# A change to a kernel

A Trainium2 kernel in Tile. Each change is traced through the code before it is run; then its result is given, and at the end why.

## The inputs

From the reference program:

~~~python
kernel_name = 'mk_gnn_preln_d1_gnn_r8_851e41'
_drawn_inputs = setup_inputs
def setup_inputs(seed: int=0):
    np.random.seed(seed)
    _w = jnp.asarray
    def _rec_inputs():
        import jax
        import jax.numpy as jnp
        _gk = jax.random.key(seed)
        x = -0.000202 + 1 * jax.random.normal(jax.random.fold_in(_gk, 1), (12500, 128), jnp.float32)
        src = jax.random.randint(jax.random.fold_in(_gk, 2), (200000,), 0, 12500, jnp.int32)
        dst = jnp.minimum((12500 * jax.random.uniform(jax.random.fold_in(_gk, 3), (200000,)) ** 2.0).astype(jnp.int32), 99999)
        _o = jnp.argsort(dst, stable=True)
        src = src[_o]
        dst = dst[_o]
        edge_attr_64 = 0.000155561 + 1.00019 * jax.random.normal(jax.random.fold_in(_gk, 11), (200000, 64), jnp.float32)
        return (x, src, dst, edge_attr_64)
    x, src, dst, edge_attr_64 = _rec_inputs()
    def _L0_gnn_setup():
        import jax, jax.numpy as jnp
        import numpy as np
        N_NODES, N_EDGES = (6250, 75000)
        NODE_DIM, EDGE_DIM = (128, 64)
        H, HD = (4, 32)
        key = jax.random.key(seed)
        k = jax.random.split(key, 6)
        node_features = jax.random.normal(k[0], (N_NODES, NODE_DIM), jnp.float32)
        edge_indices = jax.random.randint(k[1], (2, N_EDGES), 0, N_NODES, jnp.int32)
        edge_features = jax.random.normal(k[2], (N_EDGES, EDGE_DIM), jnp.float32)
        W_node = jax.random.normal(k[3], (H * HD, NODE_DIM), jnp.float32) / np.sqrt(NODE_DIM).astype(np.float32)
        W_edge = jax.random.normal(k[4], (H * HD, EDGE_DIM), jnp.float32) / np.sqrt(EDGE_DIM).astype(np.float32)
        a = jax.random.normal(k[5], (H, 3 * HD), jnp.float32)
        return {'node_features': node_features, 'edge_indices': edge_indices, 'edge_features': edge_features, 'W_node': W_node, 'W_edge': W_edge, 'a': a}
    _L0_gnn_all = _L0_gnn_setup()
    _L0_gnn_in = {k: v for k, v in _L0_gnn_all.items() if k in ('W_node', 'W_edge', 'a')}
    del _L0_gnn_all
    return {'x': x, 'src': src, 'dst': dst, 'edge_attr_64': edge_attr_64, 'L0_gnn_W_node': _L0_gnn_in['W_node'], 'L0_gnn_W_edge': _L0_gnn_in['W_edge'], 'L0_gnn_a': _L0_gnn_in['a']}
def setup_inputs(seed=0):
    import zlib
    import numpy as np
    out = dict(_drawn_inputs(seed))
    spreads = {}
    factors = {}
    for name, (base, spread) in spreads.items():
        noise = np.random.default_rng([zlib.crc32(name.encode()), seed]).standard_normal(out[name].shape)
        drawn = base * np.exp(spread * noise) if base else spread * noise
        out[name] = jnp.asarray(drawn.astype(out[name].dtype))
    for name, factor in factors.items():
        out[name] = (out[name] * factor).astype(out[name].dtype)
    return out
~~~

## The kernel

This version passes the check below. Parts that the changes do not touch are left out, as marked.

~~~python
from contextlib import ExitStack
import concourse.bass as bass
import concourse.tile as tile
from concourse import mybir
from concourse.masks import make_identity
from concourse._compat import with_exitstack
F32 = mybir.dt.float32
BF16 = mybir.dt.bfloat16
I32 = mybir.dt.int32
AF = mybir.ActivationFunctionType
OP = mybir.AluOpType
AX = mybir.AxisListType
P = 128
H, HD = 4, 32
HW = HD + 1
D = H * HD
EPS = 1e-5
SLOPE = 0.2
LN2 = 0.6931471805599453
R_CNT, R_SRC, ROW = H * HW, H * HW + 1, H * HW + 5
J = 4
GE = J * P
NE = GE - 1
WIN = 96
SPAN = 80
QG = 4
SBG = 16
PIECES = 3
SIDE = PIECES * H
NODE_T = 9
AT_ONCE = 4
RAW, MORE = 4, 2
QUADS = 8
ROWS_FROM, ROWS_AHEAD = 6, 9
BEHIND_COUNT, BEHIND_SUMS, LOADED = 5, 1, 12
SETS = max(NODE_T, QG * J)
PAD = 1 << 20
def blocks(total, step):
    return [(i, min(step, total - i)) for i in range(0, total, step)]
@with_exitstack
def kernel_body(
    ctx: ExitStack,
    tc: tile.TileContext,
    x: bass.AP,
    src: bass.AP,
    src_by_edge: bass.AP,
    dst: bass.AP,
    dst_by_edge: bass.AP,
    dst_rows: bass.AP,
    dst_ends: bass.AP,
    edge_t: bass.AP,
    w_node: bass.AP,
    w_node_t: bass.AP,
    w_edge2: bass.AP,
    a_cols: bass.AP,
    out: bass.AP,
    N: int,
    E: int,
):
    nc = tc.nc
    NP = x.shape[0]
    G = dst_rows.shape[0]
    NT = NP // P
    assert NT * P == NP >= N + WIN and x.shape[1] == D == P
    consts = ctx.enter_context(tc.tile_pool(name="consts", bufs=1))
    dram = ctx.enter_context(tc.tile_pool(name="dram", bufs=1, space=bass.MemoryType.DRAM))
    table = dram.tile([NP, ROW], F32, name="table")
    side = dram.tile([NP, SIDE], BF16, name="side")
    ident = consts.tile([P, P], F32, name="ident")
    make_identity(nc, ident)
    eps = consts.tile([P, 1], F32, name="eps")
    nc.vector.memset(eps, EPS)
    part = consts.tile([P, 1], F32, name="part")
    nc.gpsimd.iota(part, pattern=[[0, 1]], base=0, channel_multiplier=1,
                   allow_small_or_imprecise_dtypes=True)
    lane = consts.tile([P, SPAN], F32, name="lane")
    nc.gpsimd.iota(lane, pattern=[[1, SPAN]], base=0, channel_multiplier=0,
                   allow_small_or_imprecise_dtypes=True)
    ones = consts.tile([P, P], F32, name="ones")
    nc.vector.memset(ones, 1.0)
    srci = consts.tile([P, G, J], I32, name="srci")
    slot = consts.tile([P, G, J], F32, name="slot")
    node_at = consts.tile([P, G], F32, name="node_at")
    is_last = consts.tile([P, G, J], BF16, name="is_last")
    base_row = consts.tile([1, G], I32, name="base_row")
    base_side = consts.tile([1, G], I32, name="base_side")
    cont = consts.tile([1, G], F32, name="cont")
    thru = consts.tile([1, G], F32, name="thru")
    flag = consts.tile([1, 1], I32, name="flag")
    quads = blocks(G, QG)
    nq = len(quads)
    raw = RAW
    assert raw == 4 < nq and MORE < quads[raw][1]
    g_raw = quads[raw][0] + MORE
    raws = lambda q: quads[q][1] if q < raw else MORE if q == raw else 0
    ga_all = consts.tile([P, QUADS, QG, J, ROW], F32, name="ga")
    GA, GATHERED = {}, set()
    whole = lambda g: E - g * NE + 1 >= GE
    by_row = [ROWS_FROM + ROWS_AHEAD - -(k + 1) * P // ((BEHIND_COUNT + BEHIND_SUMS) * QG) for k in range(nq)]
    by_row = [q for q in by_row if q < nq and quads[q][1] == QG and whole(quads[q][0] + QG - 1)]
    is_by_row = lambda q, i, j: q in by_row and (i, j) == (QG - 1, J - 1)
    def gather(q, rows, width, lo, hi):
        g0, m = quads[q]
        ga = GA[q] = ga_all[:, q % QUADS]
        for i in range(lo, hi):
            n = -(-min(E - (g0 + i) * NE + 1, GE) // P)
            if n < J:
                nc.vector.memset(ga[:, i, n:, :], 0.0)
            for j in range(n):
                if is_by_row(q, i, j):
                    continue
                nc.gpsimd.indirect_dma_start(
                    out=ga[:, i, j, 0:width], out_offset=None, in_=rows,
                    in_offset=bass.IndirectOffsetOnAxis(ap=srci[:, g0 + i, j:j + 1], axis=0))
    def held_gather(q, i, rows, width):
        nc.vector.memset(ga_all[0:1, q % QUADS, i, 0, 0:1], 0.0)
        gather(q, rows, width, i, i + 1)
    def together(*steps):
        steps = list(steps)
        while steps:
            steps = [st for st in steps if next(st, steps) is not steps]
    by_tile = lambda d, t0, T: d.rearrange("(p t) c -> p t c", p=P)[:, t0:t0 + T, :]
    with tc.manual_schedule():
        nc.sync.dma_start(srci[:, :g_raw], src_by_edge[:, :g_raw])
        GATHERED.update(range(raw))
        early = [(q, i) for q in range(raw + 1) for i in range(raws(q))]
        for _ in range(AT_ONCE):
            q, i = early.pop(0)
            gather(q, x, D, i, i + 1)
        n_early = len(early)
        def gather_early():
            q, i = early.pop(0)
            held_gather(q, i, x, D)
        wcat = consts.tile([P, ROW], F32, name="wcat")
        heads_of = lambda t: t[:, 0:H * HW].rearrange("p (h w) -> p h w", w=HW)
        wblk = consts.tile([P, 2 * H], F32, name="wblk")
        with tc.tile_pool(name="prep", bufs=1) as prep, tc.tile_pool(
            name="prep_ps", bufs=1, space=bass.MemoryType.PSUM
        ) as prep_ps:
            wn = prep.tile([P, D], F32, name="wn")
            nc.scalar.dma_start(wn, w_node)
            we = prep.tile([P, P], F32, name="we")
            nc.scalar.dma_start(we, w_edge2)
            ab = prep.tile([P, 3, H], F32, name="ab")
            nc.scalar.dma_start(ab, a_cols)
            nc.vector.memset(wcat, 0.0)
            nc.scalar.dma_start(heads_of(wcat)[:, :, 0:HD],
                                w_node_t.rearrange("p (h d) -> p h d", d=HD))
            ws_ps = prep_ps.tile([P, 2, H], F32, name="ws_ps")
            nc.tensor.matmul(ws_ps, wn, ab[:, 0:2, :], start=True, stop=True)
            we_ps = prep_ps.tile([P, H], F32, name="we_ps")
            nc.tensor.matmul(we_ps, we, ab[:, 2, :], start=True, stop=True)
            nc.vector.tensor_copy(wcat[:, R_SRC:R_SRC + H], ws_ps[:, 0, :])
            nc.vector.tensor_copy(heads_of(wcat)[:, :, HD], ws_ps[:, 1, :])
            nc.vector.memset(wblk, 0.0)
            half = P // 2
            nc.vector.tensor_copy(wblk[0:half, 0:H], we_ps[0:half, :])
            nc.vector.tensor_copy(wblk[half:P, H:2 * H], we_ps[half:P, :])
        def statistics(pool, rows, T):
            assert nc.vector.BN_STATS_DIM == 6
            stats = pool.tile([P, SETS, 6], F32, name="stats")
            for t in range(T):
                nc.vector.bn_stats(stats[:, t, :], rows[:, t, :])
                if t % 3 == 2 or t == T - 1:
                    yield
            two = stats[:, :T, :].rearrange("p t (o k) -> p t o k", k=3)
            both = pool.tile([P, SETS, 2], F32, name="both")
            nc.vector.tensor_tensor(both[:, :T, :], two[:, :, 0, 1:3], two[:, :, 1, 1:3], op=OP.add)
            apart = pool.tile([P, SETS], F32, name="apart")
            nc.vector.tensor_tensor(apart[:, :T], two[:, :, 0, 1], two[:, :, 1, 1], op=OP.subtract)
            nc.vector.scalar_tensor_tensor(apart[:, :T], apart[:, :T], D / 4, apart[:, :T],
                                           op0=OP.mult, op1=OP.mult)
            nc.vector.tensor_tensor(apart[:, :T], apart[:, :T], both[:, :T, 1], op=OP.add)
            rstd = pool.tile([P, SETS], F32, name="rstd")
            nc.scalar.activation(rstd[:, :T], apart[:, :T], AF.Sqrt, bias=eps, scale=1 / D)
            nc.vector.reciprocal(rstd[:, :T], rstd[:, :T])
            shift = pool.tile([P, SETS], F32, name="shift")
            nc.vector.scalar_tensor_tensor(shift[:, :T], both[:, :T, 0], -0.5, rstd[:, :T],
                                           op0=OP.mult, op1=OP.mult)
            return rstd, shift
        def scaled(to, rows, T, rstd, shift):
            for t in range(T):
                nc.scalar.activation(to[:, t, :], rows[:, t, :], AF.Relu,
                                     bias=shift[:, t:t + 1], scale=rstd[:, t:t + 1])
                if t % 3 == 2 or t == T - 1:
                    yield
        RAWS = {}
        def gathered_inputs(q):
            return GA[q][:, :raws(q)].rearrange("p g j r -> p (g j) r")[:, :, 0:D]
        def raw_statistics(pool, q):
            RAWS[q] = yield from statistics(pool, gathered_inputs(q), raws(q) * J)
        def raw_scaled(q):
            rows = gathered_inputs(q)
            yield from scaled(rows, rows, raws(q) * J, *RAWS.pop(q))
        def several(n, *steps):
            k = 0
            for st in steps:
                for _ in st:
                    k += 1
                    if k % n == 0:
                        yield
        def converted(q, psum, turn_pool, copy):
# ... lines 203 to 205 left out
            def turned_over(i):
                hT_ps = psum.tile([P, 512], F32, name="acc")
                hT_ps = hT_ps.rearrange("p (j e) -> p j e", j=J)
                for j in range(J):
                    nc.tensor.transpose(hT_ps[:, j, :], ga[:, i, j, 0:D], ident)
                hT = turn_pool.tile([P, J, P], F32, name="hT_e", bufs=2)
                copy(hT, hT_ps)
                made.append(hT)
            turned_over(0)
            for i in range(m):
# ... lines 216 to 218 left out
                for k in range(J // 2):
                    row_ps = psum.tile([P, 512], F32, name="acc")
                    row_ps = row_ps.rearrange("p (j e) -> p j e", j=2)
                    for j in range(2):
                        nc.tensor.matmul(row_ps[:, j, :ROW], made[i][:, 2 * k + j, :],
                                         wcat, start=True, stop=True)
                    nc.scalar.copy(ga[:, i, 2 * k:2 * k + 2, :], row_ps[:, :, :ROW])
            rows = ga[:, :m].rearrange("p g j r -> p (g j) r")
            nc.scalar.copy(
# ... lines 228 to 231 left out
        stay = ctx.enter_context(tc.tile_pool(name="stay", bufs=1))
        raw_pool = ctx.enter_context(tc.tile_pool(name="raw", bufs=2))
        load = ctx.enter_context(tc.tile_pool(name="load", bufs=3))
        EA, DB, PW = {}, {}, {}
        first = stay.tile([1, G], F32, name="first")
        last = stay.tile([1, G], F32, name="last")
        def fetch_features(q):
            g0, m = quads[q]
            ea = EA[q] = load.tile([P, QG, 2, P], F32, name="ea")
            nc.sync.dma_start(ea[:, :m], edge_t[:, g0:g0 + m])
        def fetch_targets(q):
            g0, m = quads[q]
            db = DB[q] = load.tile([SPAN, QG, GE], I32, name="db", bufs=2)
            nc.sync.dma_start(db[:, :m, :], dst.rearrange("(g e) -> g e", e=GE)[g0:g0 + m]
                              .unsqueeze(0).to_broadcast([SPAN, m, GE]))
        with tc.tile_pool(name="node", bufs=2) as node, tc.tile_pool(
            name="node_ps", bufs=2, space=bass.MemoryType.PSUM
        ) as node_ps, tc.tile_pool(name="index", bufs=1) as index, tc.tile_pool(
            name="index_ps", bufs=1, space=bass.MemoryType.PSUM
        ) as index_ps:
            di = index.tile([P, G, J], I32, name="di")
            ends_i = index.tile([1, 2, G], I32, name="ends_i")
# ... lines 254 to 256 left out
            def indexed():
                own = index.tile([1, G], F32, name="own")
# ... lines 259 to 272 left out
                for k, of in enumerate((first, last)):
                    w = index_ps.tile([P, G], F32, name=f"wide{k}")
# ... lines 275 to 293 left out
            XT, HN, MV = {}, {}, {}
            tgt = node.tile([P, NT, H], F32, name="tgt", bufs=1)
            def load_nodes(b):
                if b < len(sets):
                    t0, T = sets[b]
                    XT[b] = node.tile([P, NODE_T, D], F32, name="xt", bufs=5)
                    nc.sync.dma_start(XT[b][:, :T, :], by_tile(x, t0, T))
            def node_statistics(b):
                if b < len(sets):
                    MV[b] = yield from statistics(node, XT[b], sets[b][1])
            def node_scaled(b):
                if b < len(sets):
                    HN[b] = node.tile([P, NODE_T, D], F32, name="hn", bufs=2)
                    yield from scaled(HN[b], XT.pop(b), sets[b][1], *MV.pop(b))
            waiting = []
            def turn_nodes(b, t1, m, row):
                hT_ps = node_ps.tile([P, 512], F32, name="hT_ps")
                hT_ps = hT_ps[:, 0:3 * P].rearrange("p (t e) -> p t e", e=P)
                for t in range(m):
                    nc.tensor.transpose(hT_ps[:, t, :], HN[b][:, t1 + t, :], ident)
                hT = node.tile([P, 3, P], F32, name="hT")
                nc.vector.tensor_copy(hT[:, :m, :], hT_ps[:, :m, :])
                waiting.append((b, t1, m, hT, row))
            def node_values():
                b, t1, m, hT, row = waiting.pop(0)
                row_ps = node_ps.tile([P, 512], F32, name="row_ps")
                row_ps = row_ps[:, 0:3 * 160].rearrange("p (t r) -> p t r", r=160)
                for t in range(m):
                    nc.tensor.matmul(row_ps[:, t, :ROW], hT[:, t, :], wcat, start=True, stop=True)
                nc.scalar.copy(row[:, t1:t1 + m, :], row_ps[:, :m, :ROW])
                t0, T = sets[b]
                if t1 + m < T:
# ... lines 326 to 329 left out
                nc.vector.memset(row[:, :T, R_CNT:R_CNT + 1], 1.0)
                nc.sync.dma_start(by_tile(table, t0, T), row[:, :T, :])
            def pieces():
                tp = node.tile([P, NT, PIECES, H], BF16, name="tp", bufs=1)
                for k in range(PIECES):
                    nc.vector.tensor_copy(tp[:, :, k, :], tgt)
                    if k < PIECES - 1:
                        nc.vector.tensor_tensor(tgt, tgt, tp[:, :, k, :], op=OP.subtract)
                nc.sync.dma_start(side.rearrange("(p t) c -> p (t c)", p=P),
                                  tp.rearrange("p t k h -> p (t k h)"))
# ... lines 340 to 346 left out
            for b, (t0, T) in enumerate(sets):
                load_nodes(b + 4)
                if b >= len(sets) - 3 and b - len(sets) + 3 < min(2, nq):
                    fetch_features(b - len(sets) + 3)
                    fetch_targets(b - len(sets) + 3)
                row = node.tile([P, NODE_T, ROW], F32, name="row")
                later = node_statistics(b + 2)
                soon = node_scaled(b + 1)
                for t1, m in blocks(T, 3):
# ... lines 356 to 359 left out
                    next(soon, None)
                    while n_early - len(early) < min(step * n_early // steps + 1, n_early):
                        gather_early()
                    step += 1
# ... lines 364 to 372 left out
            together(norm_raw)
    per = SBG // QG
    ends = [2, 2], [3, 3, 2, 2, 2, 2]
    amid = max(nq - sum(ends[0]) - sum(ends[1]), 0)
    supers = []
    for m in ends[0] + [n for _, n in blocks(amid, per)] + ends[1]:
        q0 = sum(supers[-1]) if supers else 0
        supers += [(q0, min(m, nq - q0))] if q0 < nq else []
    of_quad = {q: s for s, (q0, m) in enumerate(supers) for q in range(q0, q0 + m)}
    assert sorted(of_quad) == list(range(nq))
    with tc.tile_pool(name="work", bufs=2) as work, \
            tc.tile_pool(name="turned", bufs=1) as turned, \
            tc.tile_pool(name="ps", bufs=1, space=bass.MemoryType.PSUM) as ps:
        XW, LG, AT, U, DR = {}, {}, {}, {}, {}
        const_ps = ps.tile([P, SPAN + G + QG * H], F32, name="const_ps")
# ... lines 388 to 391 left out
        tops = consts.tile([1, H, len(supers) + 1], F32, name="tops")
        nc.vector.memset(tops, 0.0)
        def groups(s):
            q0, m = supers[s]
            g0 = quads[q0][0]
            return g0, quads[q0 + m - 1][0] + quads[q0 + m - 1][1] - g0
        U8 = mybir.dt.uint8
        def windows(of, size, g, n, engine=mybir.EngineType.SP):
            return nc.values_load_multi_w_load_instructions(
                of[0:1, g:g + n], engines=[engine], min_val=0, max_val=(N - 1) * size,
                skip_runtime_bounds_check_because="a node's row")[1]
        as_bytes = lambda d: d.bitcast(U8)
        rows_at = lambda d, at, size, n=SPAN: as_bytes(d.rearrange("n c -> (n c)"))[
            bass.ds(at, n * size)].rearrange("(n c) -> n c", c=size)
        due = {"weights": [], "inputs": [], "results": []}
        def issue(*kinds, all_of=False):
            for kind in kinds:
                for _ in range(len(due[kind]) if all_of else min(1, len(due[kind]))):
                    nc.sync.dma_start(*due[kind].pop(0))
        def fetch_windows(q):
            g0, m = quads[q]
            pw = PW[q] = load.tile([SPAN, QG, SIDE], BF16, name="pw")
            at = windows(base_side, 2 * SIDE, g0, m)
            due["weights"] += [(as_bytes(pw[:, i, :]), rows_at(side, at[i], 2 * SIDE))
                               for i in range(m)]
        ROWS = {}
        def fetch_inputs(q):
            g0, m = quads[q]
            xw = XW[q] = work.tile([SPAN, QG, D], F32, name="xw", bufs=4)
            at = ROWS[q] = windows(base_row, 4 * D, g0, m)
            due["inputs"] += [(as_bytes(xw[:, i, :]), rows_at(x, at[i], 4 * D)) for i in range(m)]
        def fetch(q):
            if q not in EA:
                fetch_features(q)
            fetch_windows(q)
            if q not in GATHERED:
                GATHERED.add(q)
                gather(q, table, ROW, raws(q), quads[q][1])
        def fetch_rows(s):
            g0, m = groups(s)
            dr = DR[s] = turned.tile([SBG * H, NE + 2], I32, name="dr", bufs=2)
            nc.sync.dma_start(dr[0:H * m, :],
                              dst_rows[g0:g0 + m, :].unsqueeze(0).to_broadcast([H, m, NE + 2]))
        def open_logits(q):
            if q == supers[of_quad[q]][0]:
                fetch_rows(of_quad[q])
            if q + 2 < nq:
                fetch(q + 2)
            AT[q] = work.tile([SPAN, QG, GE], BF16, name="at")
            LG[q] = ps.tile([P, QG, J, PIECES, H], F32, name="lg")
        def logits(q, i):
            g0, m = quads[q]
            if i >= m:
                return
            ea, db, at, lg = EA[q], DB[q], AT[q], LG[q]
            sw = PW[q][:, i, :]
            nc.vector.tensor_tensor(
                at[:, i, :], node_ps[0:SPAN, g0 + i:g0 + i + 1].to_broadcast([SPAN, GE]),
                db[:, i, :],
                op=OP.is_equal)
            for w in range(2):
                for j in (2 * w, 2 * w + 1):
                    nc.tensor.matmul(lg[:, i, j].rearrange("p k h -> p (k h)"),
                                     at[:, i, j * P:(j + 1) * P], sw,
                                     start=i + j == 0, stop=False, skip_group_check=True)
                nc.tensor.matmul(lg[:, i, 2 * w:2 * w + 2, 0, :], ea[:, i, w, :], wblk,
                                 start=False, stop=True, skip_group_check=True)
        ST = {}
        def add_pieces(q):
            if q not in ST:
                m = quads[q][1]
                st = ST[q] = work.tile([P, QG, J, H], F32, name="st")
                nc.vector.tensor_reduce(st[:, :m], LG[q][:, :m].rearrange("p g j k h -> p g j h k"),
                                        AX.X, OP.add)
        def add_sources(q):
            s = of_quad[q]
            g0, m = quads[q]
            s0, sm = groups(s)
            if s not in U:
                U[s] = turned.tile([P, J, SBG * H], F32, name="U", bufs=2)
            u = U[s][:, :, 0:sm * H].rearrange("p j (h g) -> p g j h", h=H)[:, g0 - s0:g0 - s0 + m]
            add_pieces(q)
            nc.vector.tensor_tensor(u, ST.pop(q)[:, :m], GA[q][:, :m, :, R_SRC:R_SRC + H], op=OP.add)
            for kept in (EA, DB, PW, AT, LG):
                del kept[q]
        class acc_pool:
            @staticmethod
            def tile(shape, dtype, name):
                return ps.tile(shape, dtype, name=name, bufs=3)
        XS = {}
        def run_on(n):
            unread = ps.tile([P, QG, J, PIECES, H], F32, name="lg")
            unread = unread.rearrange("p i j k h -> p (i j k h)")[:, 0:P]
            for _ in range(n):
                nc.tensor.matmul(unread, ident, ones, start=True, stop=True)
        def softmax(s):
            g0, m = groups(s)
            R = m * H
            dr = DR.pop(s)
            kp = turned.tile([SBG * H, GE + 1], F32, name="kp")
            nc.vector.tensor_tensor(kp[:R, 1:GE], dr[:R, 1:NE + 1], dr[:R, 0:NE], op=OP.is_equal)
            nc.vector.memset(kp[:R, GE:GE + 1], 0.0)
            same, same_next = kp[:R, 1:GE], kp[:R, 2:GE + 1]
            if s == len(supers) - 1:
                add_pieces(state["logits"])
                yield
            flush()
            u = U.pop(s)
            t_ps = ps.tile([SBG * H, GE], F32, name="t_ps")
            for j in range(J):
                nc.tensor.transpose(t_ps[:R, j * P:(j + 1) * P], u[:, j, :R], ident)
            low = turned.tile([P, NE], F32, name="low")
            nc.scalar.mul(low[:R], t_ps[:R, 1:GE], SLOPE)
            yield
            att = t_ps[:R, 1:GE]
            nc.vector.tensor_tensor(att, att, low[:R], op=OP.max)
            run = turned.tile([SBG * H, GE], F32, name="run")
            nc.vector.memset(run[:R, 0:1], 0.0)
            run_e = run[:R, 1:GE]
            nc.vector.tensor_tensor_scan(run_e, same, att, initial=0.0, op0=OP.mult, op1=OP.max)
            nc.scalar.copy(low[:R], att)
            ex_ps = ps.tile([P, 2 * J * SBG * H], F32, name="ex_ps", bufs=2)
            other = ex_ps[:, J * SBG * H:]
            row_ps = other[0:1, 0:R]
            nc.tensor.matmul(row_ps, run[:R, GE - 1:GE], ident[:R, :R], start=True, stop=True)
            yield
            ends = turned.tile([1, H, SBG + 1], F32, name="ends")
            nc.vector.tensor_copy(ends[:, :, 0], tops[:, :, s])
            for h in range(H):
                nc.vector.tensor_tensor_scan(ends[:, h, 1:m + 1], thru[:, g0:g0 + m],
                                             row_ps[:, h * m:(h + 1) * m], initial=tops[:, h, s:s + 1],
                                             op0=OP.mult, op1=OP.max)
            nc.vector.tensor_copy(tops[:, :, s + 1], ends[:, :, m])
            into = turned.tile([1, SBG * H], F32, name="into")
            nc.vector.tensor_tensor(into[:, :R].rearrange("o (h g) -> o h g", h=H), ends[:, :, 0:m],
                                    cont[:, g0:g0 + m].unsqueeze(1).to_broadcast([1, H, m]), op=OP.mult)
            col_ps = other[0:R, 0:1]
            nc.tensor.matmul(col_ps, into[:, :R], ones[0:1, 0:1], start=True, stop=True)
            if s == len(supers) - 1:
                run_on(8)
            yield
            col = turned.tile([SBG * H, 1], F32, name="col")
            nc.vector.tensor_copy(col[:R], col_ps)
            nc.vector.tensor_tensor_scan(att, same, att, initial=col[:R], op0=OP.mult, op1=OP.max)
            top = att
            nc.vector.tensor_tensor_scan(top[:, ::-1], same_next[:, ::-1], att[:, ::-1],
                                         initial=0.0, op0=OP.mult, op1=OP.max)
            ex = turned.tile([SBG * H, GE], F32, name="ex")
            nc.vector.memset(ex[:R, 0:1], 0.0)
            nc.vector.tensor_tensor(ex[:R, 1:GE], low[:R], top, op=OP.subtract)
            nc.scalar.activation(ex[:R, 1:GE], ex[:R, 1:GE], AF.Exp)
            if state.pop("held", None):
                divide(*state.pop("division"))
            fac = turned.tile([SBG * H, 1], F32, name="fac")
            nc.scalar.activation(fac[:R], top[:, 0:1], AF.Exp, bias=col[:R], scale=-1.0)
            nc.vector.scalar_tensor_tensor(run_e, same_next, 0.0, top,
                                           op0=OP.is_equal, op1=OP.mult)
            diag = turned.tile([SBG * H, SBG * H], F32, name="diag")
            nc.vector.tensor_scalar(diag[:R, :R], ident[:R, :R], fac[:R], None, op0=OP.mult)
            yield
            for j in range(J):
                nc.tensor.transpose(ex_ps[:, j * SBG * H:j * SBG * H + R], ex[:R, j * P:(j + 1) * P],
                                    ident[:R, :R])
            other = acc_pool.tile([P, 512], F32, name="acc")
            fac_ps = other[:, 0:R]
            nc.tensor.matmul(fac_ps, ones[:R, :], diag[:R, :R], start=True, stop=True)
            facs = turned.tile([P, SBG * H], F32, name="facs", bufs=2)
            nc.scalar.copy(facs[:, :R], fac_ps)
            top_ps = other[:, 512 - J * SBG * H:].rearrange("p (j r) -> p j r", j=J)[:, :, 0:R]
            for j in range(J):
                nc.tensor.transpose(top_ps[:, j, :], run[:R, j * P:(j + 1) * P], ident[:R, :R])
            if s == len(supers) - 1:
                run_on(1)
            xs = turned.tile([P, J, SBG * (H + 1)], F32, name="xs", bufs=2)
            nc.vector.memset(xs[:, :, 0:m], 1.0)
            nc.scalar.copy(xs[:, :, m:m + R], top_ps)
            XS[s] = ex_ps[:, 0:J * SBG * H].rearrange("p (j r) -> p j r", j=J), xs, facs
            yield
        ROW_TILES = {}
        def loaded_by_row():
            def sources_of(q):
                g = quads[q][0] + QG - 1
                of = work.tile([1, P], I32, name="of")
                nc.sync.dma_start(of, src.rearrange("(o e) -> o e", o=1)[:, (g + 1) * GE - P:(g + 1) * GE])
                return of
            of = sources_of(by_row[0]) if by_row else None
            yield
            for k, q in enumerate(by_row):
                at_row = work.tile([1, P], I32, name="at_row")
                nc.vector.tensor_scalar(at_row, of, float(4 * ROW), None, op0=OP.mult)
                tile_q = work.tile([P, ROW], F32, name="by_row")
                for p in range(P):
                    if p == P // 2 and k + 1 < len(by_row):
                        of = sources_of(by_row[k + 1])
                    if p % LOADED == 0:
                        at = windows(at_row, 4 * ROW, p, min(LOADED, P - p), mybir.EngineType.Activation)
                    nc.scalar.dma_start(as_bytes(tile_q[p:p + 1, :]),
                                        rows_at(table, at[p % LOADED], 4 * ROW, 1))
                    if p == P - 1:
                        ROW_TILES[q] = tile_q
                    yield
        def load_rows(q, n):
            for _ in range(n if q >= ROWS_FROM else 0):
                next(row_steps, None)
        row_steps = loaded_by_row()
        next(row_steps)
        begun = []
        state = {}
        def complete():
            division = None if "held" in state else state.pop("division", None)
            if begun:
                complete_group(*begun.pop())
            if division:
                divide(*division)
        def complete_group(q, i, ga, hot, pt, acc, fc):
            g0, m = quads[q]
            g = g0 + i
            if g:
                before = state["before"]
                nc.vector.tensor_tensor(
                    ga[0:1, i, 0, 0:H * HW].rearrange("p (h w) -> p h w", w=HW),
                    before[WIN:WIN + 1, 0:H * HW].rearrange("p (h w) -> p h w", w=HW),
                    fc.unsqueeze(2).to_broadcast([1, H, HW]), op=OP.mult)
                nc.scalar.copy(ga[0:1, i, 0, R_CNT:R_CNT + 1], before[WIN:WIN + 1, R_CNT:R_CNT + 1])
                load_rows(q, BEHIND_COUNT)
            nc.tensor.matmul(acc, hot[:, i, 0, :], ga[:, i, 0, :], start=False, stop=True)
            nc.scalar.copy(pt[:, i, :], acc)
            state["before"] = acc
            load_rows(q, BEHIND_SUMS)
            parts = {nq - 1: (2, 3), nq - 2: (2,), nq - 3: (2,)}.get(q, ())
            if i + 1 in parts or i == m - 1:
                lo = max([k for k in parts if k <= i], default=0)
                den = work.tile([SPAN, QG, H], F32, name="den")
                nc.scalar.activation(den[:, lo:i + 1, :], pt[0:SPAN, lo:i + 1, R_SRC:R_SRC + H],
                                     AF.Exp, scale=-1.0)
                state["division"] = q, pt, den, lo, i + 1
        FREE = 2
        HOT, RES = {}, {}
        hot_all = work.tile([P, 3, QG, J, WIN + 1], F32, name="hot", bufs=1)
        nc.vector.memset(hot_all[:, :, :, :, SPAN:WIN], 0.0)
        def marks(q):
            g0, m = quads[q]
            hot = hot_all[:, q % 3]
            nc.scalar.copy(hot[:, :m, :, WIN], is_last[:, g0:g0 + m, :])
            if q >= nq - FREE:
                for i in range(m):
                    for j in range(J):
                        nc.gpsimd.tensor_scalar(hot[:, i, j, 0:SPAN], lane, slot[:, g0 + i, j:j + 1],
                                                None, op0=OP.is_equal)
            return hot
        def sums(q):
            for k in range(nq - 3, nq) if q == nq - 3 else [q] if q < nq - 3 else []:
                fetch_inputs(k)
            g0, m = quads[q]
            s = of_quad[q]
            s0, sm = groups(s)
            ga = GA.pop(q)
            heads = lambda t: t[:, :, 0:sm * H].rearrange("p j (h g) -> p j h g", h=H)
            ex, xs, facs = XS[s]
            fc = facs[WIN:WIN + 1, 0:sm * H].rearrange("p (h g) -> p h g", h=H)
            pt = work.tile([WIN + 1, QG, ROW], F32, name="pt", bufs=3)
            hot = HOT.pop(q) if q in HOT else marks(q)
            beside = xs[:, :, 0:sm * (H + 1)].rearrange("p j (h g) -> p g j h", g=sm)
            nc.scalar.copy(ga[:, :m, :, R_CNT:R_SRC + H], beside[:, g0 - s0:g0 - s0 + m])
            def weigh(i):
                if i < m:
                    val = ga[:, i, :, 0:H * HW].rearrange("p j (h w) -> p j h w", w=HW)
                    weight = heads(ex)[:, :, :, g0 + i - s0]
                    nc.vector.tensor_tensor(
                        val, val, weight.unsqueeze(3).to_broadcast([P, J, H, HW]), op=OP.mult)
            ahead = 1 if q >= nq - 2 else 0
            for i in range(ahead):
                weigh(i)
            for i in range(m):
                g = g0 + i
                if q == nq - 1 - FREE and i == 1:
                    for k in range(FREE):
                        HOT[nq - FREE + k] = marks(nq - FREE + k)
                weigh(i + ahead)
                if q < nq - FREE:
                    nc.vector.tensor_tensor(
                        hot[:, i, :, 0:SPAN], lane_ps.unsqueeze(1).to_broadcast([P, J, SPAN]),
                        slot[:, g, :].unsqueeze(2).to_broadcast([P, J, SPAN]), op=OP.is_equal)
                acc = ps.tile([P, 512], F32, name="acc", bufs=3)[0:WIN + 1, 0:ROW]
                for j in range(1, J):
                    nc.tensor.matmul(acc, hot[:, i, j, :], ga[:, i, j, :], start=j == 1, stop=False)
                complete()
                begun.append((q, i, ga, hot, pt, acc, fc[:, :, g - s0]))
                issue("inputs", "results", *(["inputs"] * 3 if q == nq - 3 else []))
                yield
        def divide(q, pt, den, lo, hi):
            issue("results", *(["inputs"] if q >= nq - 3 else []), all_of=True)
            n, R = hi - lo, SPAN
            xw = XW[q][:, lo:hi]
            pt = pt[0:R, lo:hi]
            den = den[:, lo:hi]
            val = pt[:, :, 0:H * HW].rearrange("p g (h w) -> p g h w", w=HW)
            nc.vector.scalar_tensor_tensor(
                den, pt[:, :, R_CNT:R_CNT + 1].to_broadcast([R, n, H]), float(E), den,
                op0=OP.subtract, op1=OP.mult)
            nc.vector.scalar_tensor_tensor(den, den, -1.0, val[:, :, :, HD],
                                           op0=OP.mult, op1=OP.add)
            nc.vector.reciprocal(share_ps[0:R, :n, :], den)
            if not lo:
                RES[q] = work.tile([SPAN, QG, D], F32, name="res")
            res = RES[q][:, lo:hi]
            nc.vector.tensor_tensor(
                res[:, :n, :].rearrange("p g (h d) -> p g h d", d=HD), val[:, :, :, 0:HD],
                share_ps[0:R, :n, :].unsqueeze(3).to_broadcast([R, n, H, HD]), op=OP.mult)
            add = nc.gpsimd if q == nq - 2 or q == nq - 3 and lo else nc.vector
            add.tensor_tensor(res[:, :n, :], res[:, :n, :], xw, op=OP.add)
            due["results"] += [(rows_at(out, ROWS[q][lo + i], 4 * D), as_bytes(res[:, i, :]))
                               for i in range(n)]
            if q >= nq - 3:
                issue("results", all_of=True)
        def all_logits(q):
            flush()
            open_logits(q)
            if q in by_row:
                nc.scalar.copy(GA[q][:, QG - 1, J - 1, :], ROW_TILES.pop(q))
            for i in range(QG):
                logits(q, i)
                issue("weights")
                if i == QG - 1 and q + 2 < nq:
                    issue("weights", all_of=True)
                    fetch_targets(q + 2)
                yield
            state["logits"] = q
        def flush():
            if "logits" in state:
                add_sources(state.pop("logits"))
        def late(q, copy=nc.scalar.copy):
            return [converted(q, acc_pool, work, copy)]
        def normed(q):
            return several(2, raw_statistics(raw_pool, q), raw_scaled(q))
        def checked():
            bad = turned.tile([1, 2, G], F32, name="bad")
            nc.vector.tensor_tensor(bad[:, 0, :], last, first, op=OP.subtract)
            yield
# ... lines 731 to 739 left out
            fell = turned.tile([P, -(-G // P)], F32, name="fell")
            nc.vector.memset(fell, 0.0)
            for k, (g0, n) in enumerate(blocks(G, P)):
                rows = turned.tile([P, NE + 1], I32, name="rows")
                nc.scalar.dma_start(rows[:n], dst_rows[g0:g0 + n, 0:NE + 1])
                yield
                falls = turned.tile([P, NE], F32, name="low")
# ... lines 747 to 749 left out
            fell_ps = acc_pool.tile([P, 512], F32, name="acc")[0:1, 0:fell.shape[1]]
            nc.tensor.matmul(fell_ps, ones[:, 0:1], fell, start=True, stop=True)
            worst = turned.tile([1, 3], F32, name="worst")
# ... lines 753 to 760 left out
        with tc.manual_schedule():
            for q in range(min(2, nq)):
                fetch(q)
                issue("weights", all_of=True)
            on_vector = nc.vector.tensor_copy
            assert supers[0] == (0, 2) and supers[1] == (2, 2)
            held = [(q, i) for q in range(raw, min(QUADS, nq)) for i in range(raws(q), quads[q][1])]
            GATHERED.update(range(raw, QUADS))
            def some(*numbers):
                for n in numbers:
                    for _ in range(min(n, len(held))):
                        held_gather(*held.pop(0), table, ROW)
                    yield
            together(some(2, 0, 1, 0, 1), *late(0, on_vector), normed(1))
# ... lines 775 to 809 left out
            flush()
            last_sums = sums(nq - 1)
            together(last_sums)
            complete()
            complete()
    with tc.If(redo > 0):
        tile_any_order(tc, x, src, dst, edge_t, table, side, wblk, ident, part, out, by_tile, E)
@with_exitstack
def tile_any_order(ctx, tc, x, src, dst, edge_t, table, side, wblk, ident, part, out, by_tile, E):
    nc = tc.nc
    NP, EP = x.shape[0], src.shape[0]
    NT = NP // P
    pool = ctx.enter_context(tc.tile_pool(name="any", bufs=1))
    psum = ctx.enter_context(tc.tile_pool(name="any_ps", bufs=1, space=bass.MemoryType.PSUM))
    dram = ctx.enter_context(tc.tile_pool(name="any_dram", bufs=1, space=bass.MemoryType.DRAM))
    states = dram.tile([NP + P, ROW], F32, name="states")
    zero = pool.tile([P, 9, ROW], F32, name="zero")
# ... lines 827 to 830 left out
    trash = pool.tile([P, 1], F32, name="trash")
    nc.vector.tensor_scalar(trash, part, float(NP), None, op0=OP.add)
    mid = pool.tile([P, 1], F32, name="mid")
    nc.vector.memset(mid, 63.0 * LN2)
    power = pool.tile([P, 1], F32, name="power")
    nc.scalar.activation(power, part, AF.Exp, bias=mid, scale=-LN2)
    bound = pool.tile([P, 1], F32, name="bound")
# ... lines 838 to 841 left out
    with tc.For_i(0, EP // (2 * P), 1) as pair:
        eT = pool.tile([P, 1, P], F32, name="any_eT")
        nc.sync.dma_start(eT, pairs[:, bass.ds(pair, 1), :])
        lg = psum.tile([P, 2, H], F32, name="any_lg")
        nc.tensor.matmul(lg, eT[:, 0, :], wblk, start=True, stop=True)
        for c in range(2):
            si = pool.tile([P, 1], I32, name="any_si")
            di = pool.tile([P, 1], I32, name="any_di")
            nc.sync.dma_start(si, src_c[bass.ds(pair * 2 + c, 1)].rearrange("c p o -> (c p) o"))
            nc.sync.dma_start(di, dst_c[bass.ds(pair * 2 + c, 1)].rearrange("c p o -> (c p) o"))
            dfl = pool.tile([P, 1], F32, name="any_df")
            nc.vector.tensor_scalar(dfl, di, float(NP - 1), None, op0=OP.min)
            nc.vector.tensor_copy(di, dfl)
            ga = pool.tile([P, ROW], F32, name="any_ga")
            tg = pool.tile([P, SIDE], BF16, name="any_tg")
            st = pool.tile([P, ROW], F32, name="any_st")
            for o, i, ix in ((ga, table, si), (tg, side, di),
                             (st, states[0:NP], di)):
                nc.gpsimd.indirect_dma_start(
                    out=o, out_offset=None, in_=i,
                    in_offset=bass.IndirectOffsetOnAxis(ap=ix[:, 0:1], axis=0))
            dT = psum.tile([P, P], F32, name="any_dT")
            nc.tensor.transpose(dT, dfl.to_broadcast([P, P]), ident)
            same = pool.tile([P, P], F32, name="any_same")
            nc.vector.tensor_tensor(same, dT, dfl.to_broadcast([P, P]), op=OP.is_equal)
            att = pool.tile([P, H], F32, name="any_att")
# ... lines 868 to 872 left out
            aT = psum.tile([P, H, P], F32, name="any_aT")
            for h in range(H):
                nc.tensor.transpose(aT[:, h, :], att[:, h:h + 1].to_broadcast([P, P]), ident)
            masked = pool.tile([P, H, P], F32, name="any_masked")
            nc.vector.tensor_tensor(masked, aT, same.unsqueeze(1).to_broadcast([P, H, P]), op=OP.mult)
            top = pool.tile([P, H], F32, name="any_top")
# ... lines 879 to 881 left out
            ex = pool.tile([P, 2, H], F32, name="any_ex")
# ... lines 883 to 889 left out
            sums = psum.tile([P, ROW], F32, name="any_sums")
# ... lines 891 to 896 left out
            late = pool.tile([P, 2], F32, name="any_late")
# ... lines 898 to 900 left out
            ati = pool.tile([P, 1], I32, name="any_ati")
# ... lines 902 to 905 left out
    for t0, T in blocks(NT, 9):
        tab = pool.tile([P, 9, ROW], F32, name="any_tab")
        nc.sync.dma_start(tab[:, :T, :], by_tile(states[0:NP], t0, T))
        xt = pool.tile([P, 9, D], F32, name="any_xt")
        nc.sync.dma_start(xt[:, :T, :], by_tile(x, t0, T))
        others = pool.tile([P, 9], F32, name="any_others")
        nc.vector.tensor_scalar(others[:, :T], tab[:, :T, R_CNT], -1.0, float(E),
                                op0=OP.mult, op1=OP.add)
        den = pool.tile([P, 9, H], F32, name="any_den")
# ... lines 915 to 920 left out
        res = pool.tile([P, 9, D], F32, name="any_res")
# ... lines 922 to 926 left out
_INS = ['x', 'src', 'dst', 'edge_attr_64', 'L0_gnn_W_node', 'L0_gnn_W_edge', 'L0_gnn_a']
def laid_out(x, src, dst, edge, w_node, w_edge, a):
    import numpy as np
    N, E = x.shape[0], src.shape[0]
    G = -(-E // NE)
    NP = -(-(N + WIN) // P) * P
    fill = G * NE - E
    def grouped(v, pad):
        v = np.concatenate([v, np.full((fill, *v.shape[1:]), pad, v.dtype)])
        v = v.reshape(G, NE, *v.shape[1:])
        return np.concatenate([np.full((G, 1, *v.shape[2:]), pad, v.dtype), v], 1)
# ... lines 938 to 940 left out
    before = np.concatenate([minus, places[:-1, -1]])
    after = np.concatenate([places[1:, 1], minus])
# ... lines 943 to 963 left out
def kernel(**inputs):
    import numpy as _np
    import concourse.bacc as _bacc
    import concourse.tile as _tile
    from concourse import mybir as _mybir
    from concourse.bass_utils import run_bass_kernel_spmd as _run
    nc = _bacc.Bacc("TRN2", target_bir_lowering=False, num_devices=1)
    arrays, args = {}, []
    for name, v in laid_out(*[_np.asarray(inputs[n]) for n in _INS]).items():
        v = _np.ascontiguousarray(v)
        arrays[f"in_{name}_dram"] = v
        args.append(nc.dram_tensor(f"in_{name}_dram", v.shape, _mybir.dt.from_np(v.dtype), kind="ExternalInput").ap())
    N, E = inputs["x"].shape[0], inputs["src"].shape[0]
    args.append(nc.dram_tensor("out_0_dram", arrays["in_x_dram"].shape, _mybir.dt.float32, kind="ExternalOutput").ap())
# ... lines 978 to 982 left out
~~~

## The check

Each version is built for the chip and then run in the instruction-level simulator with its race detector on. The run must end, and the outputs must be finite and agree with the reference within bounds. A version can fail by a data race, a semaphore race, a deadlock, NaN or inf, wrong values, a read of memory that it has not written, or a refusal by the build. The simulator fills memory that was never written with NaN and refuses most reads of bytes that still belong to an earlier tile. Tile gives a tile its slot at its first write; tiles of one tag take their slots in the order in which the code first writes them, while other ready work may be reordered; a deadlock over slots is found when the kernel is built. The race detector takes semaphore waits and drains, with what follows from them, as order. Queue order serves between TensorE's matmuls and transposes, except in the row-tile case below; on another engine it does not order a compute instruction's write after an earlier compute instruction's read, whatever the distance. It also counts as data races, when nothing orders them, two engines on one PSUM bank and 32-partition quadrant, reads included; two matmuls from different row tiles of one tiling mode into one bank and quadrant; and two Pool instructions in which different Q7 cores both read or both write the same 16 partitions, the cores being counted from each operand's start partition. A wait on an engine's compute instruction covers its earlier compute instructions. Most reads of SBUF or PSUM bytes last written under another tensor's name are refused, padding included.

## Change 1, to the kernel above

~~~diff
--- before.py
+++ after.py
@@ -32,7 +32,7 @@
 RAW, MORE = 4, 2
 QUADS = 8
 ROWS_FROM, ROWS_AHEAD = 6, 9
-BEHIND_COUNT, BEHIND_SUMS, LOADED = 5, 1, 12
+BEHIND_COUNT, BEHIND_SUMS, BEHIND_QUAD = 5, 1, 8
 SETS = max(NODE_T, QG * J)
 PAD = 1 << 20
 def blocks(total, step):
@@ -96,7 +96,8 @@
     ga_all = consts.tile([P, QUADS, QG, J, ROW], F32, name="ga")
     GA, GATHERED = {}, set()
     whole = lambda g: E - g * NE + 1 >= GE
-    by_row = [ROWS_FROM + ROWS_AHEAD - -(k + 1) * P // ((BEHIND_COUNT + BEHIND_SUMS) * QG) for k in range(nq)]
+    a_quad = (BEHIND_COUNT + BEHIND_SUMS) * QG + BEHIND_QUAD
+    by_row = [ROWS_FROM + ROWS_AHEAD - -(k + 1) * P // a_quad for k in range(nq)]
     by_row = [q for q in by_row if q < nq and quads[q][1] == QG and whole(quads[q][0] + QG - 1)]
     is_by_row = lambda q, i, j: q in by_row and (i, j) == (QG - 1, J - 1)
     def gather(q, rows, width, lo, hi):
@@ -579,14 +580,14 @@
             for k, q in enumerate(by_row):
                 at_row = work.tile([1, P], I32, name="at_row")
                 nc.vector.tensor_scalar(at_row, of, float(4 * ROW), None, op0=OP.mult)
-                tile_q = work.tile([P, ROW], F32, name="by_row")
+                tile_q = work.tile([P, ROW], F32, name="by_row", bufs=3)
                 for p in range(P):
                     if p == P // 2 and k + 1 < len(by_row):
                         of = sources_of(by_row[k + 1])
-                    if p % LOADED == 0:
-                        at = windows(at_row, 4 * ROW, p, min(LOADED, P - p), mybir.EngineType.Activation)
+                    if p % a_quad == 0:
+                        at = windows(at_row, 4 * ROW, p, min(a_quad, P - p), mybir.EngineType.Activation)
                     nc.scalar.dma_start(as_bytes(tile_q[p:p + 1, :]),
-                                        rows_at(table, at[p % LOADED], 4 * ROW, 1))
+                                        rows_at(table, at[p % a_quad], 4 * ROW, 1))
                     if p == P - 1:
                         ROW_TILES[q] = tile_q
                     yield
@@ -625,6 +626,8 @@
                 nc.scalar.activation(den[:, lo:i + 1, :], pt[0:SPAN, lo:i + 1, R_SRC:R_SRC + H],
                                      AF.Exp, scale=-1.0)
                 state["division"] = q, pt, den, lo, i + 1
+            if i == m - 1:
+                load_rows(q + 1, BEHIND_QUAD)
         FREE = 2
         HOT, RES = {}, {}
         hot_all = work.tile([P, 3, QG, J, WIN + 1], F32, name="hot", bufs=1)
~~~

### Trace

1. Hunks in diff order.
 - Constants: `LOADED` (12) goes and `BEHIND_QUAD` (8) comes.
 - `by_row`: the divisor becomes `a_quad = (5+1)*4 + 8 = 32` instead of 24. This alters which quads skip one gather, at slot `q % 8`, group 3, column 3 of `ga_all`.
 - `loaded_by_row`: tag "by_row" goes from the pool's 2 slots to 3 of [128, 138] F32. Index loads on Activation fetch 32 values instead of 12.
 - `complete_group`: `load_rows(q + 1, BEHIND_QUAD)` after a quad's last group issues 8 more row DMAs on Activation's queue.

2. Names. Does anything printed still use `LOADED`? Its three uses (`p % LOADED`, `min(LOADED, P - p)`, `at[p % LOADED]`) are all replaced. `a_quad` is set in `kernel_body` before `loaded_by_row` is defined, so the closure finds it. `q`, `i` and `m` in `complete_group` are its own. Closed.

3. The list `by_row`. G = ceil(200000/511) = 392 and nq = 98, every quad having four groups. `-(k + 1) * P // a_quad` parses as (-(k+1)*128)//32 = -4(k+1), so `by_row` is 15 + 4(k+1): 19, 23, 27, ..., 91, 95, which is 20 quads. For q=95 the last group is 383, and 200000 - 383*511 + 1 = 4288 >= 512, so `whole` holds. No entry repeats. The smallest is 19, so the held quads 4 to 7 and the converted quads 0 to 4 are untouched, and `gather` skips exactly the column that `all_logits` fills for the same `q in by_row`.

4. Counting the row steps. `row_steps` is advanced once at creation and stops after the first `sources_of`. After that each `next` issues one row DMA.
 - End of quad 5: `load_rows(6, 8)` passes `q >= ROWS_FROM`, giving 8 rows.
 - Quad 6: four groups of 5+1 bring it to 32, and its end to 40.
 - In general, after quad q's 24 the total is 32(q-5).
 - Tile k needs 128(k+1), reached at q = 5+4(k+1): tile 0 at the last group of quad 9, tile 1 at 13, tile 10 at 49, tile 19 at 85.
 - The extra 8 at quad 9's end start tile 1.
 `ROW_TILES[q] = tile_q` runs before the `yield` of p=127, so the 128th call publishes the tile. No extra call is needed.

5. Is the tile published before `ROW_TILES.pop(q)`? The loop that interleaves logits and sums is left out. Tile k is finished with the last group of quad q-10, where q is the quad using it: 9 for 19, 49 for 59, 81 for 91, 85 for 95. The printed buffers also bound the lag. `open_logits(q-2)` calls `fetch(q)`, whose gather overwrites `ga_all[:, q % 8]`, the storage of quad q-8. `complete_group` for q-8 still reads `ga[:, i, 0, :]`, so the trace must have passed that call before this gather for the base's values to be right. That interleaving is not edited. Quad q-10's last group is completed earlier still. For 19: quad 11 is done before `fetch(19)`, and tile 0 was done at quad 9. For 95: quad 87 is done, and tile 19 came at 85. Neither a KeyError nor a half-filled tile follows.

6. The slots of "by_row". Tile k is first written at the end of quad 5+4k, tile k+3 at the end of quad 17+4k. Tile k is read by `nc.scalar.copy(GA[q][:, QG - 1, J - 1, :], ...)` in `all_logits(19+4k)`. Can the write of tile k+3 come ahead of that copy on the same Activation stream and wait for ever? Tile 3 is first written when quad 17 ends, and quad 17 uses `XS[s]` of the super 16..19. `softmax` of that super transposes `U.pop(s)`, which needs the logits of all four quads, 19 included. The copy therefore precedes.
 Middle: tile 13 starts at the end of quad 57 and needs tile 10, read at logits 59, within super 56..59. Last: tile 19 starts at the end of 81 and needs tile 16, read at 83, within super 80..83. Supers of four run from 4 to 83, so the phase always matches. With two slots tile 2 would start at quad 13's end and need logits 19, which no printed line guarantees; the third slot removes that cycle.

7. Indices and source words. `p % 32 == 0` gives loads at p = 0, 32, 64, 96, each `at_row[0:1, p:p+32]`, the last covering 96..127. `at[p % 32]` stays below 32, and the next group is loaded only after `at[31]` was used, so no value is taken from an older group. `at_row` is fully written by VectorE from `of`, which one DMA fills with 128 words. `sources_of` for the next quad still runs at p=64, before the next tile's `tensor_scalar`. `of` and `at_row` alternate two slots; the slot taken by tile k+2 belongs to tile k, whose last load is at p=96 of tile k. Largest byte offset: 12499*552, inside `table`.

8. Registers on Activation. Can 32 values live together? The old group held 12, the new one 32 until its last row DMA. Only this call of `windows` names Activation in the printed lines; the others default to SP. The Trainium skill does not say how many registers a sequencer has, so this cannot be closed by a count. A refusal would appear in the build, yet no printed limit is exceeded. It remains the main open risk.

9. Extra DMAs and neighbours. `nc.scalar.dma_start` into `tile_q[p:p+1, :]` is an ordinary 552-byte copy from DRAM to SBUF, legal on this queue. The Trainium skill says DMAs through one engine are not ordered among themselves, but the 128 rows are disjoint and the copy out of the tile waits on all their completions through Tile's dependencies. The eight extra follow the `den` activation, which they do not touch: they read `table` and `at_row`. `table` is written only in the node phase, and that write is tracked before these reads.

10. The copy's destination. Column (3, 3) of slot q % 8 is last touched by quad q-8's sums, whose readers are tracked on `ga_all`; the gathers of q write other columns. The copy writes all 138 columns, so `add_sources` and `weigh` read written bytes. Closed.

11. End of the stream. Tile 19's last row is at quad 85. Later calls, including `load_rows(98, 8)` after quad 97, use `next(row_steps, None)`, which returns None. No tile is left unread, since 95 is below 98.

12. Space. One more "by_row" slot adds 552 bytes per partition before padding, in SBUF. The listed pools come to roughly 205,000 of about 212,992 bytes, with some tiles left out; the growth is small. No PSUM tag changes.

13. Weighing. The row budget meets its quads exactly (128 = 4*32), and the riskiest new access, tile k+3 overwriting tile k's slot, is closed by `u = U.pop(s)` in `softmax` of the shared super. Registers remain open without a known limit, so a build refusal is the only residual fault. The forecast is a pass.

Verdict before the run: it passes the check (chance of passing: 77 in 100).

### Result

The version passed the check.

## Why change 1 passed

A near version deadlocked:

~~~text
DeadlockException: Deadlock detected!
Tile by_row_24692 (needed by I-24758, InstDMACopy from kernel.py::589) is waiting for a slot of tag 'by_row' (without tag= or offset=, a tile's tag is its name) of pool 'work' (bufs=2); all of that tag's slots are held by by_row_22524, by_row_23645.
If the tiles on a line above must be live at the same time, raise bufs= for their tag or give some of them another tag.
  line 981, in kernel: with _tile.TileContext(nc) as tc:
~~~

From that version to this one:

~~~diff
--- before.py
+++ after.py
@@ -581,5 +581,5 @@
                 at_row = work.tile([1, P], I32, name="at_row")
                 nc.vector.tensor_scalar(at_row, of, float(4 * ROW), None, op0=OP.mult)
-                tile_q = work.tile([P, ROW], F32, name="by_row")
+                tile_q = work.tile([P, ROW], F32, name="by_row", bufs=3)
                 for p in range(P):
                     if p == P // 2 and k + 1 < len(by_row):
@@ -628,5 +628,5 @@
                 state["division"] = q, pt, den, lo, i + 1
             if i == m - 1:
-                load_rows(q, BEHIND_QUAD)
+                load_rows(q + 1, BEHIND_QUAD)
         FREE = 2
         HOT, RES = {}, {}
~~~

Row budget: `a_quad` is 32, so a tile's 128 rows span four quads, and tile k is read at quad 19+4k by `nc.scalar.copy(GA[q][:, QG - 1, J - 1, :], ROW_TILES.pop(q))`.

The risk is on Activation: that stream carries both the row DMAs and this copy. If a new tile's first DMA stands ahead of the copy that frees its slot, neither can proceed.

With `bufs=3`, tile k+3 takes tile k's slot. Its first row comes with the end of quad 17+4k, which needs `XS` of a super that also holds quad 19+4k (16..19 up to 80..83). `softmax` pops `U` for that super only after its last logits, so the copy is already earlier in the stream.

With two slots in this version, tile 2 would have to reuse tile 0's slot at quad 13's end, in super 12..15, while the freeing copy belongs to quad 19. The near version has this line without `bufs=3`. Its message shows a row tile waiting, "(bufs=2)", with both slots held by earlier ones. The message does not number them.

The old kernel's two slots met 24 rows a quad; what ordered its copy lies in the left-out loop. The deciding rule is Tile's: a slot is taken at first write and returned after the last reader.

On a chip. No chip run of this version is shown, and a pass in the simulator leaves that open.

The trace in hindsight. The forecast was right. Step 6 decided it: it gave the tile, the freeing copy and the super that puts the copy first.

False words: step 1 "[128, 138]", step 10 "all 138 columns", and "552" in steps 7, 9 and 12. `ROW` is 4*33+5 = 137, so a row is 548 bytes and the last offset is 12499*548.

Step 5 leaned on the left-out loop. Step 12's "roughly 205,000" is an estimate over partly left-out tiles. Step 8's doubt, 32 values live on Activation, is settled for this build by the pass.

To carry over. When a change issues a tile's writes earlier, find for each reuse of a slot the read that frees it, and check that this read stands before the new first write on the same engine's stream.
